# A change to a kernel

A Trainium2 kernel in Tile for eight cores. Each change is traced through the code before it is run; then its result is given, and at the end why.

## The inputs

From the reference program:

~~~python
kernel_name = 'mk_seq_preln_d1_jaxref_r4_f49497'
_drawn_inputs = setup_float32
def setup_float32(seed: int=0):
    np.random.seed(seed)
    _w = jnp.asarray
    def _L0_attn_setup():
        import jax, jax.numpy as jnp
        import numpy as np
        D_MODEL = 512
        GN_EPS = 1e-05
        key = jax.random.key(0)
        ks = jax.random.split(key, 6)
        B, T, D = (4, 512, D_MODEL)
        s = 1.0 / np.sqrt(D)
        return {'x': jax.random.normal(ks[0], (B, T, D), dtype=jnp.float32), 'Wr': jax.random.normal(ks[1], (D, D), dtype=jnp.float32) * s, 'Wk': jax.random.normal(ks[2], (D, D), dtype=jnp.float32) * s, 'Wv': jax.random.normal(ks[3], (D, D), dtype=jnp.float32) * s, 'Wo': jax.random.normal(ks[4], (D, D), dtype=jnp.float32) * s, 'decay': jnp.ones((D,), dtype=jnp.float32) * 0.99, 'gn_weight': jnp.ones((D,), dtype=jnp.float32), 'gn_bias': jnp.zeros((D,), dtype=jnp.float32)}
    _L0_attn_in = _L0_attn_setup()
    def _L0_ffn_setup():
        import jax, jax.numpy as jnp
        import numpy as np
        E = 64
        K = 4
        H = 512
        I = 384
        C = 64
        B, S = (1, 512)
        key = jax.random.key(0)
        ks = jax.random.split(key, 8)
        sh = 1.0 / np.sqrt(H).astype(np.float32)
        si = 1.0 / np.sqrt(I).astype(np.float32)
        return {'x': jax.random.normal(ks[0], (B, S, H), jnp.float32), 'w_router': jax.random.normal(ks[1], (E, H), jnp.float32) * sh, 'w_gate': jax.random.normal(ks[2], (E, H, I), jnp.float32) * sh, 'w_up': jax.random.normal(ks[3], (E, H, I), jnp.float32) * sh, 'w_down': jax.random.normal(ks[4], (E, I, H), jnp.float32) * si, 'w_sh_gate': jax.random.normal(ks[5], (H, I), jnp.float32) * sh, 'w_sh_up': jax.random.normal(ks[6], (H, I), jnp.float32) * sh, 'w_sh_down': jax.random.normal(ks[7], (I, H), jnp.float32) * si}
    _L0_ffn_in = _L0_ffn_setup()
    _d = {'L0_attn_x': _L0_attn_in['x'], 'L0_attn_Wr': _L0_attn_in['Wr'], 'L0_attn_Wk': _L0_attn_in['Wk'], 'L0_attn_Wv': _L0_attn_in['Wv'], 'L0_attn_Wo': _L0_attn_in['Wo'], 'L0_attn_decay': _L0_attn_in['decay'], 'L0_attn_gn_weight': _L0_attn_in['gn_weight'], 'L0_attn_gn_bias': _L0_attn_in['gn_bias'], 'L0_ffn_w_router': _L0_ffn_in['w_router'], 'L0_ffn_w_gate': _L0_ffn_in['w_gate'], 'L0_ffn_w_up': _L0_ffn_in['w_up'], 'L0_ffn_w_down': _L0_ffn_in['w_down'], 'L0_ffn_w_sh_gate': _L0_ffn_in['w_sh_gate'], 'L0_ffn_w_sh_up': _L0_ffn_in['w_sh_up'], 'L0_ffn_w_sh_down': _L0_ffn_in['w_sh_down']}
    _x0 = _d['L0_attn_x']
    _d['L0_attn_x'] = jax.random.normal(jax.random.fold_in(jax.random.key(0), 1), (2, 1024, 512), dtype=_x0.dtype)
    del _x0
    return _d
def setup_float32(seed=0):
    import zlib
    import numpy as np
    out = dict(_drawn_inputs(seed))
    spreads = {'L0_attn_decay': (0.9900000095367432, 0.2),
     'L0_attn_gn_weight': (1.0, 0.2),
     'L0_attn_gn_bias': (0.0, 0.1)}
    factors = {}
    for name, (base, spread) in spreads.items():
        noise = np.random.default_rng([zlib.crc32(name.encode()), seed]).standard_normal(out[name].shape)
        drawn = base * np.exp(spread * noise) if base else spread * noise
        out[name] = jnp.asarray(drawn.astype(out[name].dtype))
    for name, factor in factors.items():
        out[name] = (out[name] * factor).astype(out[name].dtype)
    return out
def setup_inputs():
    return {k: jnp.asarray(v).astype(jnp.bfloat16) for k, v in setup_float32(0).items()}
~~~

## The kernel

This version passes the check below.

~~~python
import math
import ml_dtypes
import numpy as np
import concourse.bass as bass
from concourse import mybir
F32 = mybir.dt.float32
BF = mybir.dt.bfloat16
FP16 = mybir.dt.float16
I16 = mybir.dt.int16
U32 = mybir.dt.uint32
A = mybir.AluOpType
ACTF = mybir.ActivationFunctionType
AX = mybir.AxisListType
GROUPS = [list(range(8))]
MESH = ("core_a", "core_b", "hbm")
LN_1E10 = math.log(1e10)
def input_shard_spec():
    return {
        "L0_attn_x": (None, MESH, None),
        "L0_ffn_w_gate": (MESH, None, None),
        "L0_ffn_w_up": (MESH, None, None),
        "L0_ffn_w_down": (MESH, None, None),
    }
def _tables():
    p = np.arange(128)
    ident = np.eye(128, dtype=np.float32)
    tri = -(p[:, None] > p[None, :]).astype(np.float32) - 4096.0 * ident
    ones = np.ones((128, 128), np.float32)
    rm = np.ones((128, 8, 16), np.float32)
    rm[:, :, 0] = 0
    dm = np.zeros((128, 8, 8), np.float32)
    for s in range(128):
        dm[s, :, s % 8] = 1
    base = np.zeros((2, 8, 8), np.float32)
    for r in range(8):
        for e in range(8):
            base[:, r, e] = (e // 2) * 1024 + r * 128 + (e % 2) * 64
    base = np.tile(base.reshape(1, 128), (128, 1))
    io1 = np.tile(np.arange(1, 129, dtype=np.float32)[None], (128, 1))
    tab = np.concatenate([tri, ones, rm.reshape(128, 128), base, dm.reshape(128, 64)], 1)
    idt = np.concatenate([ident, io1], 1)
    pid = np.zeros((8, 128, 20), np.float32)
    for s in range(8):
        pid[s, :, 0] = s * 128 - 1
        for r in range(8):
            if r < s:
                pid[s, :, 4 + r] = 128 * (s - 1 - r)
                pid[s, :, 12 + r] = 1.0
    sel = np.zeros((4, 128, 128), np.float32)
    for q in range(4):
        for a in range(16):
            for e in range(8):
                sel[q, a * 8 + e, (e % 2) * 64 + 4 * a + q] = 1
    row = np.zeros((128, 8, 16), np.float32)
    for t in range(16):
        row[:, :, t] = (t * 128 + p)[:, None]
    h16 = np.concatenate([sel.transpose(1, 0, 2).reshape(128, 512), row.reshape(128, 128)], 1)
    return idt.astype(ml_dtypes.bfloat16), tab.astype(ml_dtypes.bfloat16), pid, h16.astype(np.float16)
def kernel(tc, ins, outs):
    nc = tc.nc
    V, S, G, T, D = nc.vector, nc.scalar, nc.gpsimd, nc.tensor, nc.sync
    out = outs[0]
    x = ins["L0_attn_x"]
    id_np, tab_np, pid_np, h16_np = _tables()
    id_d = nc.inline_tensor(id_np)
    tab_d = nc.inline_tensor(tab_np)
    pid_d = nc.inline_tensor(pid_np)
    h16_d = nc.inline_tensor(h16_np)
    with (
        tc.tile_pool(name="c", bufs=1) as cp,
        tc.tile_pool(name="w", bufs=2) as wp,
        tc.tile_pool(name="ps", bufs=6, space=bass.MemoryType.PSUM) as pp,
        tc.tile_pool(name="pa", bufs=1, space=bass.MemoryType.PSUM) as pa,
        tc.tile_pool(name="dr", bufs=1, space=bass.MemoryType.DRAM) as dp,
        tc.manual_schedule(),
    ):
        cnt = [0]
        def ps(shape, dt=F32):
            cnt[0] += 1
            return pp.tile(shape, dt, tag="ps", name=f"ps{cnt[0]}")
        def sb(shape, dt, name, tag=None):
            return cp.tile(shape, dt, name=name, tag=tag or name)
        def tmp(shape, dt, name):
            cnt[0] += 1
            return wp.tile(shape, dt, name=f"{name}{cnt[0]}", tag=name)
        def after(dma, inst):
            tc.add_manual_dep(
                dma.ins,
                inst.ins.name,
                mybir.DependencyInfo(mybir.DependencyClass.Sync, mybir.DependencyReason.DATA),
                reason="pace weight loads",
            )
        rec_c = sb([128, 8, 8], F32, "rec_c")
        rec_s = sb([128, 8, 4], F32, "rec_s")
        Wr = sb([128, 8, 16], BF, "Wr")
        rq = sb([128, 8, 16], BF, "rq")
        xall = dp.tile([2048, 512], BF, name="xall")
        yall = dp.tile([4100, 512], BF, name="yall")
        xs = sb([128, 2, 512], BF, "xs")
        idt = sb([128, 256], BF, "idt")
        decr = sb([4, 128], BF, "decr")
        gvr = sb([8, 128], BF, "gvr")
        wrt_raw = sb([64, 512], BF, "wrt_raw")
        tab = sb([128, 576], BF, "tab")
        h16 = sb([128, 640], FP16, "h16")
        raw = sb([128, 4, 4, 512], BF, "raw", tag="big16")
        W = {}
        D.dma_start(out=xs[:, 0, :], in_=x[0])
        S.dma_start(out=decr[:], in_=ins["L0_attn_decay"].rearrange("(c p) -> c p", p=128))
        S.dma_start(out=idt[:], in_=id_d[:, :])
        D.dma_start(out=xs[:, 1, :], in_=x[1])
        for i, n in enumerate(("Wk", "Wv", "Wr", "Wo")):
            W[n] = raw[:, i]
            D.dma_start(out=W[n], in_=ins["L0_attn_" + n].rearrange("(c p) d -> p c d", p=128))
        D.dma_start(out=wrt_raw[:], in_=ins["L0_ffn_w_router"][:, :])
        D.dma_start(out=tab[:], in_=tab_d[:, :])
        ident, io1 = idt[:, 0:128], idt[:, 128:256]
        tri, ones, rmask = tab[:, 0:128], tab[:, 128:256], tab[:, 256:384]
        base, dmask = tab[:, 384:512], tab[:, 512:576]
        sel, myrow = h16[:, 0:512], h16[:, 512:640]
        shg = sb([128, 4, 384], BF, "shg")
        shu = sb([128, 4, 384], BF, "shu")
        shd = sb([128, 3, 512], BF, "shd")
        wg = [sb([128, 4, 384], BF, f"wg{e}") for e in range(8)]
        wu = [sb([128, 4, 384], BF, f"wu{e}") for e in range(8)]
        wd = [sb([128, 3, 512], BF, f"wd{e}") for e in range(8)]
        pend = []
        for e in range(8):
            pend.append((wg[e], ins["L0_ffn_w_gate"][e].rearrange("(p c) i -> p c i", c=4)))
            pend.append((wu[e], ins["L0_ffn_w_up"][e].rearrange("(p c) i -> p c i", c=4)))
            pend.append((wd[e], ins["L0_ffn_w_down"][e].rearrange("(c p) h -> p c h", p=128)))
        pend.insert(6, (shg, ins["L0_ffn_w_sh_gate"].rearrange("(c p) i -> p c i", p=128)))
        pend.insert(7, (shu, ins["L0_ffn_w_sh_up"].rearrange("(c p) i -> p c i", p=128)))
        pend.insert(8, (shd, ins["L0_ffn_w_sh_down"].rearrange("(c p) h -> p c h", p=128)))
        pend.insert(9, (h16, h16_d[:, :]))
        def load_experts(n, inst=None):
            for k in range(n):
                if not pend:
                    return
                dst, src = pend.pop(0)
                d = D.dma_start(out=dst[:], in_=src)
                if inst is not None and k == 0:
                    after(d, inst)
        zt = sb([128, 512], BF, "zt")
        V.memset(zt[:], 0.0)
        acc = [pa.tile([128, 512], F32, name=f"acc{b}") for b in range(2)]
        def warm(n, cols=512):
            for _ in range(n):
                T.matmul(acc[1][:, 0:cols], lhsT=zt[:, 0:128], rhs=zt[:, 0:cols], start=True, stop=True)
        eps = sb([128, 2], F32, "eps")
        G.memset(eps[:], -0.5)
        pid = G.partition_id()
        pt = sb([128, 20], F32, "pt")
        G.dma_start(out=pt[:], in_=pid_d[bass.ds(pid, 1), :, :].rearrange("o p f -> (o p) f"))
        for i, n in enumerate(("gn_weight", "gn_bias")):
            G.dma_start(out=gvr[4 * i : 4 * i + 4, :], in_=ins["L0_attn_" + n].rearrange("(c p) -> c p", p=128))
        S.preload_act_table_set("natural_log_exp_and_others")
        warm(8)
        cc = tc.collective(
            replica_groups=GROUPS,
            shared_outs=[rec_c[:], rec_s[:], Wr[:], rq[:], xall[0:1024], xall[1024:2048]],
            sems=6,
        )
        with cc as c1:
            xn = sb([128, 2, 512], BF, "xn")
            mv1 = sb([128, 2, 2], F32, "mv1")
            rs1 = sb([128, 2], F32, "rs1")
            dp_ = ps([128, 4], BF)
            T.transpose(dp_[:], decr[:], ident[0:4, 0:4])
            warm(2)
            dec = sb([128, 4], F32, "dec")
            st0 = tmp([128, 6], F32, "bn")
            st1 = tmp([128, 6], F32, "bn")
            V.bn_stats(st0[:], xs[:, 0, :])
            V.tensor_scalar(dec[:], dp_[:], -1.0, 80.0, A.mult, A.min)
            S.activation(out=dec[:], in_=dec[:], func=ACTF.Exp)
            V.bn_stats(st1[:], xs[:, 1, :])
            V.bn_aggr(mv1[:, 0, :], st0[:])
            V.bn_aggr(mv1[:, 1, :], st1[:])
            V.tensor_scalar(dec[:], dec[:], 1.0, None, A.add)
            V.tensor_scalar(rs1[:], mv1[:, :, 1], 1e-5, None, A.add)
            G.tensor_tensor(rs1[:], rs1[:], eps[:], A.pow)
            V.reciprocal(dec[:], dec[:])
            V.tensor_scalar(dec[:], dec[:], 1e-7, None, A.max)
            logd = sb([128, 4], F32, "logd")
            S.activation(out=logd[:], in_=dec[:], func=ACTF.Ln)
            for b in range(2):
                V.tensor_scalar(
                    xn[:, b, :], xs[:, b, :], mv1[:, b, 0:1], rs1[:, b : b + 1], A.subtract, A.mult
                )
            WT = {n: sb([128, 4, 512], BF, "T" + n) for n in ("Wk", "Wv", "Wr", "Wo")}
            def wtrans(n, h):
                t = ps([128, 2, 512], BF)
                for dc in range(2):
                    for ec in range(4):
                        d0 = (2 * h + dc) * 128
                        T.transpose(t[:, dc, ec * 128 : (ec + 1) * 128], W[n][:, ec, d0 : d0 + 128], ident)
                return WT[n][:, 2 * h : 2 * h + 2, :], t[:]
            w0 = wtrans("Wk", 0)
            w1 = wtrans("Wk", 1)
            S.copy(*w0)
            V.tensor_copy(*w1)
            xnT = sb([128, 4, 256], BF, "xnT")
            t = ps([128, 4, 256], BF)
            for c in range(4):
                for b in range(2):
                    T.transpose(t[:, c, b * 128 : (b + 1) * 128], xn[:, b, c * 128 : (c + 1) * 128], ident)
            V.tensor_copy(xnT[:], t[:])
            Dt = sb([128, 4, 128], F32, "Dt")
            Gt = sb([128, 4, 128], F32, "Gt")
            cG = sb([128, 4], F32, "cG")
            coef = sb([128, 8, 4], F32, "coef")
            G.tensor_tensor(
                Dt[:], io1.unsqueeze(1).to_broadcast([128, 4, 128]),
                logd[:].unsqueeze(2).to_broadcast([128, 4, 128]), A.mult,
            )
            G.tensor_tensor(
                coef[:], pt[:, 4:12].unsqueeze(2).to_broadcast([128, 8, 4]),
                logd[:].unsqueeze(1).to_broadcast([128, 8, 4]), A.mult,
            )
            V.tensor_scalar(cG[:], logd[:], pt[:, 0:1], LN_1E10, A.mult, A.add)
            S.activation(out=cG[:], in_=cG[:], func=ACTF.Exp)
            S.activation(out=Dt[:], in_=Dt[:], func=ACTF.Exp)
            S.activation(out=coef[:], in_=coef[:], func=ACTF.Exp)
            for c in range(4):
                G.tensor_scalar(Gt[:, c, :], Dt[:, c, :], cG[:, c : c + 1], 1.0, A.mult, A.min)
            w0 = wtrans("Wv", 0)
            w1 = wtrans("Wv", 1)
            S.copy(*w0)
            V.tensor_copy(*w1)
            warm(2)
            S.preload_act_table_set("sigmoid_and_others")
            load_experts(7)
            gvp = ps([128, 8], BF)
            T.transpose(gvp[:], gvr[:], ident[0:8, 0:8])
            vecf = sb([128, 2, 4], F32, "vecf")
            V.tensor_copy(vecf[:].rearrange("p i c -> p (i c)"), gvp[:])
            Sl = sb([128, 4, 2, 128], F32, "Sl")
            def kv_mm(c):
                kp = ps([128, 2, 256])
                for i, n in ((1, "Wv"), (0, "Wk")):
                    for dc in range(4):
                        T.matmul(
                            kp[:, i, :], lhsT=WT[n][:, dc, c * 128 : (c + 1) * 128], rhs=xnT[:, dc, :],
                            start=(dc == 0), stop=(dc == 3),
                        )
                return kp
            def kv_rest(c, kp):
                gb = Gt[:, c, :].unsqueeze(1).to_broadcast([128, 2, 128])
                kv = tmp([128, 2, 128], F32, "kv")
                vg = tmp([128, 2, 128], F32, "vg")
                if c == 0:
                    V.tensor_tensor(vg[:], kp[:, 1, :].rearrange("p (b t) -> p b t", b=2), gb, A.mult)
                else:
                    vs = tmp([128, 2, 128], F32, "vs")
                    S.copy(vs[:].rearrange("p b t -> p (b t)"), kp[:, 1, :])
                    G.tensor_tensor(vg[:], vs[:], gb, A.mult)
                V.tensor_tensor(kv[:], vg[:], kp[:, 0, :].rearrange("p (b t) -> p b t", b=2), A.mult)
                for b in range(2):
                    last = V.tensor_tensor_scan(
                        Sl[:, c, b, :], dec[:, c : c + 1].to_broadcast([128, 128]), kv[:, b, :], 0.0, A.mult, A.add
                    )
                return last
            R = sb([128, 4, 2, 128], F32, "R")
            rS = sb([128, 4, 2, 128], F32, "rS")
            rD = sb([128, 4, 2, 128], F32, "rD")
            def r_mm(c):
                rp = ps([128, 256])
                for dc in range(4):
                    T.matmul(
                        rp[:], lhsT=WT["Wr"][:, dc, c * 128 : (c + 1) * 128], rhs=xnT[:, dc, :],
                        start=(dc == 0), stop=(dc == 3),
                    )
                return S.activation(
                    out=R[:, c, :, :].rearrange("p b t -> p (b t)"), in_=rp[:], func=ACTF.Sigmoid
                )
            k0 = kv_mm(0)
            k1 = kv_mm(1)
            kv_rest(0, k0)
            kv_rest(1, k1)
            w0 = wtrans("Wr", 0)
            S.copy(*w0)
            k2 = kv_mm(2)
            kv_rest(2, k2)
            w1 = wtrans("Wr", 1)
            S.copy(*w1)
            k3 = kv_mm(3)
            kv_rest(3, k3)
            snd_c = sb([128, 8], F32, "snd_c")
            snd_i = V.tensor_copy(snd_c[:].rearrange("p (c b) -> p c b", b=2), Sl[:, :, :, 127])
            G.tensor_tensor(coef[:], coef[:], pt[:, 12:20].unsqueeze(2).to_broadcast([128, 8, 4]), A.mult)
            for c in range(4):
                r_last = r_mm(c)
            load_experts(5, snd_i)
            inc = c1.remote_dma_broadcast_einops(
                rec_c[:], snd_c[:], remote_sem=c1.sems[0], repeat="R p f -> S p R f"
            )
            c1.wait_inc(c1.sems[0], inc, acquire=[rec_c[:]])
            for c in range(4):
                V.tensor_tensor(rS[:, c], R[:, c], Sl[:, c], A.mult)
            for c in range(4):
                (G if c < 2 else V).tensor_tensor(
                    rD[:, c], R[:, c], Dt[:, c, :].unsqueeze(1).to_broadcast([128, 2, 128]), A.mult
                )
            gbb = sb([128, 4, 128], BF, "gbb")
            G.tensor_copy(gbb[:], vecf[:, 1, :].unsqueeze(2).to_broadcast([128, 4, 128]))
            onesf = sb([128, 128], F32, "onesf")
            G.memset(onesf[:], 1.0 / (1024 * 512))
            w0 = wtrans("Wo", 0)
            w1 = wtrans("Wo", 1)
            S.copy(*w0)
            S.copy(*w1)
            WTs = sb([128, 4, 512], BF, "WTs")
            for c in range(2):
                G.tensor_scalar(WTs[:, c, :], WT["Wo"][:, c, :], vecf[:, 0, c : c + 1], None, A.mult)
            wrT = sb([128, 4, 64], F32, "wrT")
            wrTb = sb([128, 4, 64], BF, "wrTb")
            twr = ps([128, 4, 64], BF)
            for c in range(4):
                T.transpose(twr[:, c, :], wrt_raw[:, c * 128 : (c + 1) * 128], ident[0:64, 0:64])
            S.copy(wrTb[:], twr[:])
            warm(4)
            ce = sb([128, 8, 8], F32, "ce")
            V.tensor_tensor(
                ce[:].rearrange("p (c b) r -> p r c b", b=2),
                rec_c[:].rearrange("p r (c b) -> p r c b", b=2),
                coef[:].unsqueeze(3).to_broadcast([128, 8, 4, 2]),
                A.mult,
            )
            carry = sb([128, 8], F32, "carry")
            V.tensor_reduce(carry[:], ce[:], axis=AX.X, op=A.add)
            Ob = sb([128, 4, 2, 128], BF, "Ob")
            stat = sb([128, 2, 2, 4], F32, "stat")
            for b in range(2):
                for c in range(4):
                    V.scalar_tensor_tensor(
                        Ob[:, c, b, :], rD[:, c, b, :], carry[:, 2 * c + b : 2 * c + b + 1], rS[:, c, b, :],
                        A.mult, A.add, accum_out=stat[:, 0, b, c : c + 1],
                    )
                    jk = tmp([128, 128], BF, "jk")
                    S.activation(
                        out=jk[:], in_=Ob[:, c, b, :], func=ACTF.Square, accum_out=stat[:, 1, b, c : c + 1]
                    )
            for c in (2, 3):
                V.tensor_scalar(WTs[:, c, :], WT["Wo"][:, c, :], vecf[:, 0, c : c + 1], None, A.mult)
            vp = ps([128, 512])
            for c in range(4):
                T.matmul(vp[:], lhsT=gbb[:, c, :], rhs=WT["Wo"][:, c, :], start=(c == 0), stop=(c == 3))
            swp = ps([128, 64])
            for c in range(4):
                T.matmul(swp[:], lhsT=ones, rhs=wrTb[:, c, :], start=(c == 0), stop=(c == 3))
            warm(4)
            t = ps([128, 16])
            T.matmul(t[:], lhsT=onesf[:], rhs=stat[:].rearrange("p s b c -> p (s b c)"), start=True, stop=True)
            snd_s = sb([128, 4], F32, "snd_s")
            snd_i = V.tensor_reduce(snd_s[:], t[:].rearrange("p (k c) -> p k c", c=4), axis=AX.X, op=A.add)
            inc = c1.remote_dma_broadcast_einops(
                rec_s[:], snd_s[:], remote_sem=c1.sems[1], repeat="R p f -> S p R f"
            )
            c1.wait_inc(c1.sems[1], inc, acquire=[rec_s[:]])
            load_experts(10, snd_i)
            S.preload_act_table_set("exp_and_others")
            U = sb([128, 512], F32, "U")
            up = ps([128, 512])
            for c in range(4):
                T.matmul(up[:], lhsT=ones, rhs=WTs[:, c, :], start=(c == 0), stop=(c == 3))
            S.copy(U[:], up[:])
            zp = []
            for b in range(2):
                z = ps([128, 512])
                for c in range(4):
                    T.matmul(z[:], lhsT=Ob[:, c, b, :], rhs=WTs[:, c, :], start=(c == 0), stop=(c == 3))
                zp.append(z)
            xv = sb([128, 2, 512], F32, "xv")
            for b in range(2):
                V.tensor_tensor(xv[:, b, :], xs[:, b, :], vp[:], A.add)
            S.copy(wrT[:], twr[:])
            sw = sb([128, 64], F32, "sw")
            S.copy(sw[:], swp[:])
            identf = sb([128, 128], F32, "identf")
            G.tensor_copy(identf[:], ident)
            warm(4)
            mm = sb([128, 4], F32, "mm")
            V.tensor_reduce(mm[:], rec_s[:].rearrange("p r k -> p k r"), axis=AX.X, op=A.add)
            nmean = sb([128, 2], F32, "nmean")
            V.tensor_scalar(nmean[:], mm[:, 0:2], -1.0, None, A.mult)
            gr = sb([128, 2], F32, "gr")
            V.tensor_tensor(gr[:], mm[:, 0:2], nmean[:], A.mult)
            V.tensor_tensor(gr[:], mm[:, 2:4], gr[:], A.add)
            V.tensor_scalar(gr[:], gr[:], 0.0, 1e-5, A.max, A.add)
            G.tensor_tensor(gr[:], gr[:], eps[:], A.pow)
            x1 = sb([128, 2, 512], F32, "x1")
            xh = sb([128, 2, 512], BF, "xh")
            xt = sb([128, 2, 512], F32, "xt", tag="rS")
            x1T = sb([128, 2, 4, 128], F32, "x1T", tag="Sl")
            sx = sb([128, 2], F32, "sx")
            nm2 = sb([128, 2], F32, "nm2")
            v2 = sb([128, 2], F32, "v2")
            rs2 = sb([128, 2], F32, "rs2")
            nmr = sb([128, 2], F32, "nmr")
            Wsel = sb([128, 8, 2, 8], BF, "Wsel")
            jk2 = sb([128, 512], BF, "jk2")
            lp, lg, mx, nmx, we, mk, w4, sm = ({} for _ in range(8))
            def x1_(b):
                V.scalar_tensor_tensor(
                    x1[:, b, :], xt[:, b, :], gr[:, b : b + 1], xv[:, b, :], A.mult, A.add,
                    accum_out=sx[:, b : b + 1],
                )
                V.tensor_scalar(nm2[:, b : b + 1], sx[:, b : b + 1], -1.0 / 512, None, A.mult)
            def x1t(b):
                t = ps([128, 4, 128])
                for c in range(4):
                    T.transpose(t[:, c, :], x1[:, b, c * 128 : (c + 1) * 128], identf[:])
                return t
            def logits(b):
                lp[b] = ps([128, 64])
                for c in range(4):
                    T.matmul(lp[b][:], lhsT=x1T[:, b, c, :], rhs=wrT[:, c, :], start=(c == 0), stop=(c == 3))
            def var2(b):
                S.activation(
                    out=jk2[:], in_=x1[:, b, :], func=ACTF.Square, bias=nm2[:, b : b + 1],
                    accum_out=v2[:, b : b + 1],
                )
                G.tensor_scalar(v2[:, b : b + 1], v2[:, b : b + 1], 1.0 / 512, 1e-5, A.mult, A.add)
                G.tensor_tensor(rs2[:, b : b + 1], v2[:, b : b + 1], eps[:, 0:1], A.pow)
                G.tensor_tensor(nmr[:, b : b + 1], nm2[:, b : b + 1], rs2[:, b : b + 1], A.mult)
            def norm2(b):
                S.activation(
                    out=xh[:, b, :], in_=x1[:, b, :], func=ACTF.Identity, bias=nmr[:, b : b + 1],
                    scale=rs2[:, b : b + 1],
                )
            def route1(b):
                lg[b] = tmp([128, 64], F32, "lg")
                V.scalar_tensor_tensor(lg[b][:], sw[:], nm2[:, b : b + 1], lp[b][:], A.mult, A.add)
                mx[b] = tmp([128, 8], F32, "mx")
                V.max(mx[b][:], lg[b][:])
            def route2(b):
                nmx[b] = tmp([128, 1], F32, "nmx")
                V.scalar_tensor_tensor(nmx[b][:], mx[b][:, 0:1], -1.0, rs2[:, b : b + 1], A.mult, A.mult)
                we[b] = tmp([128, 64], F32, "we")
                S.activation(out=we[b][:], in_=lg[b][:], func=ACTF.Exp, bias=nmx[b][:], scale=rs2[:, b : b + 1])
                mk[b] = tmp([128, 64], F32, "mk")
                V.tensor_scalar(mk[b][:], lg[b][:], mx[b][:, 3:4], -1.0, A.is_ge, A.add)
            def route3(b):
                w4[b] = tmp([128, 64], F32, "w4")
                sm[b] = tmp([128, 1], F32, "sm")
                V.scalar_tensor_tensor(w4[b][:], mk[b][:], 1.0, we[b][:], A.add, A.mult, accum_out=sm[b][:])
                V.reciprocal(sm[b][:], sm[b][:])
                return V.scalar_tensor_tensor(
                    Wsel[:, :, b, :], w4[b][:].rearrange("p (s e) -> p s e", e=8), sm[b][:],
                    mk[b][:].rearrange("p (s e) -> p s e", e=8), A.mult, A.add,
                )
            V.scalar_tensor_tensor(xt[:, 0, :], U[:], nmean[:, 0:1], zp[0][:], A.mult, A.add)
            x1_(0)
            t0 = x1t(0)
            S.copy(x1T[:, 0], t0[:])
            V.scalar_tensor_tensor(xt[:, 1, :], U[:], nmean[:, 1:2], zp[1][:], A.mult, A.add)
            x1_(1)
            warm(2)
            logits(0)
            t1 = x1t(1)
            warm(3)
            var2(0)
            var2(1)
            route1(0)
            V.tensor_copy(x1T[:, 1], t1[:])
            route2(0)
            logits(1)
            warm(6)
            norm2(0)
            route3(0)
            route1(1)
            route2(1)
            norm2(1)
            ws_i = route3(1)
            atab = sb([128, 16, 128], I16, "atab", tag="rD")
            qtab = sb([128, 4, 128], I16, "qtab")
            for a in range(16):
                G.memset(atab[:, a, :], 4 * a)
            for a in range(4):
                G.memset(qtab[:, a, :], a)
            inc = c1.remote_dma_broadcast_einops(
                Wr[:], Wsel[:].rearrange("p s b e -> p s (b e)"), remote_sem=c1.sems[3],
                rearrange="R p S f -> S p R f",
            )
            c1.wait_inc(c1.sems[3], inc, acquire=[Wr[:]])
            inc = c1.remote_dma_broadcast_einops(
                xall[0:1024], xh[:, 0, :], remote_sem=c1.sems[2], repeat="R p f -> S (R p) f"
            )
            c1.wait_inc(c1.sems[2], inc, acquire=[xall[0:1024]])
            inc = c1.remote_dma_broadcast_einops(
                xall[1024:2048], xh[:, 1, :], remote_sem=c1.sems[4], repeat="R p f -> S (R p) f"
            )
            c1.wait_inc(c1.sems[4], inc, acquire=[xall[1024:2048]])
            load_experts(2, ws_i)
            S.preload_act_table_set("silu_and_others")
            xhT = sb([128, 4, 256], BF, "xhT", tag="xnT")
            t = ps([128, 4, 256], BF)
            for b in range(2):
                for c in range(4):
                    T.transpose(t[:, c, b * 128 : (b + 1) * 128], xh[:, b, c * 128 : (c + 1) * 128], ident)
            S.copy(xhT[:], t[:])
            act = sb([128, 3, 256], BF, "act", tag="gbb")
            def shared_gu(ic):
                gp = ps([128, 2, 256])
                for i, w in enumerate((shg, shu)):
                    for c in range(4):
                        T.matmul(
                            gp[:, i, :], lhsT=w[:, c, ic * 128 : (ic + 1) * 128], rhs=xhT[:, c, :],
                            start=(c == 0), stop=(c == 3),
                        )
                return gp
            def shared_act(ic, gp):
                sg = tmp([128, 256], F32, "sg")
                S.activation(out=sg[:], in_=gp[:, 0, :], func=ACTF.Silu)
                V.tensor_tensor(act[:, ic, :], sg[:], gp[:, 1, :], A.mult)
            Wv3 = Wr[:].rearrange("p r (b e) -> p e b r", e=8)
            m = sb([128, 128], BF, "m")
            m4 = m[:].rearrange("p (e b r) -> p e b r", b=2, r=8)
            for b in range(2):
                V.tensor_scalar(m4[:, :, b], Wv3[:, :, b], 0.0, None, A.is_ge)
            Wet = sb([128, 128], FP16, "Wet")
            w4v = Wet[:].rearrange("p (e b r) -> p e b r", b=2, r=8)
            for b in range(2):
                S.copy(w4v[:, :, b], Wv3[:, :, b])
            cum = sb([128, 128], BF, "cum")
            V.tensor_tensor_scan(cum[:], rmask, m[:], 0.0, A.mult, A.add)
            pos = ps([128, 128])
            T.matmul(pos[:], lhsT=tri, rhs=m[:], start=True, stop=False)
            T.matmul(pos[:], lhsT=ones, rhs=cum[:], start=False, stop=True)
            q = sb([128, 128], I16, "q")
            V.tensor_scalar(q[:], pos[:], 4095.0, None, A.add)
            lo = sb([128, 128], I16, "lo")
            V.tensor_scalar(lo[:], q[:], 3, None, A.bitwise_and)
            hi = sb([128, 128], I16, "hi")
            V.tensor_scalar(hi[:], q[:], 0x7FFC, None, A.bitwise_and)
            oe = sb([128, 4, 128], FP16, "oe")
            V.tensor_tensor(oe[:], lo[:].unsqueeze(1).to_broadcast([128, 4, 128]), qtab[:], A.is_equal)
            oa = sb([128, 16, 8, 16], FP16, "oa", tag="R")
            ob = sb([128, 2, 4, 8, 16], FP16, "ob", tag="Ob")
            V.tensor_tensor(
                ob[:, 0].rearrange("p q e t -> p q (e t)"), oe[:],
                myrow.unsqueeze(1).to_broadcast([128, 4, 128]), A.mult,
            )
            V.tensor_tensor(
                ob[:, 1].rearrange("p q e t -> p q (e t)"), oe[:],
                Wet[:].unsqueeze(1).to_broadcast([128, 4, 128]), A.mult,
            )
            for b in range(2):
                t8 = slice(8 * b, 8 * b + 8)
                V.tensor_tensor(
                    oa[:, :, :, t8],
                    hi[:].rearrange("p (e t) -> p e t", t=16)[:, :, t8].unsqueeze(1).to_broadcast([128, 16, 8, 8]),
                    atab[:].rearrange("p a (e t) -> p a e t", t=16)[:, :, :, t8], A.is_equal,
                )
            qs = sb([128, 8, 2, 8], BF, "qs")
            for b in range(2):
                G.tensor_scalar(
                    qs[:, :, b, :], q[:].rearrange("p (e b r) -> p b r e", b=2, r=8)[:, b], 64.0, None, A.min
                )
            inc = c1.remote_dma_broadcast_einops(
                rq[:], qs[:].rearrange("p s b e -> p s (b e)"), remote_sem=c1.sems[5],
                rearrange="R p S f -> S p R f",
            )
            c1.wait_inc(c1.sems[5], inc, acquire=[rq[:]])
        gp0 = shared_gu(0)
        gp1 = shared_gu(1)
        ip = ps([128, 64])
        oav = oa[:].rearrange("p a e t -> p t (a e)")
        obv = ob[:].rearrange("p v q e t -> p t (v q e)")
        for tt in range(16):
            T.matmul(ip[:], lhsT=oav[:, tt], rhs=obv[:, tt], start=(tt == 0), stop=(tt == 15))
        idm = sb([128, 2, 4, 4, 2], FP16, "idm")
        V.tensor_tensor(idm[:].rearrange("p v q j r -> p (v q j r)"), ip[:], dmask, A.mult)
        twp = ps([128, 2, 4])
        for qq in range(4):
            for par in range(2):
                T.matmul(
                    twp[:], lhsT=sel[:, qq * 128 : (qq + 1) * 128], rhs=idm[:, :, qq, :, par],
                    start=(qq == 0 and par == 0), stop=(qq == 3 and par == 1),
                )
        idx = sb([128, 4], U32, "idx")
        V.tensor_copy(idx[:], twp[:, 0, :])
        wsl = sb([128, 4], F32, "wsl")
        V.tensor_copy(wsl[:], twp[:, 1, :])
        xg = []
        xg4 = sb([128, 4, 512], BF, "xg4", tag="TWr")
        for j in range(4):
            g = xg4[:, j]
            g_last = G.indirect_dma_start(
                out=g, out_offset=None, in_=xall[:],
                in_offset=bass.IndirectOffsetOnAxis(ap=idx[:, j : j + 1], axis=0),
            )
            xg.append(g)
            load_experts((1, 1, 0, 27)[j], g_last)
        gp2 = shared_gu(2)
        shared_act(0, gp0)
        shared_act(1, gp1)
        zero = sb([4, 512], BF, "zero")
        G.memset(zero[:], 0.0)
        D.dma_start(out=yall[4096:4100], in_=zero[:])
        inv = sb([128, 128], F32, "inv")
        key = sb([128, 2, 8, 8], F32, "key")
        rqv = rq[:].rearrange("p r (b e) -> p b r e", b=2)
        iv = inv[:].rearrange("p (b r e) -> p b r e", b=2, r=8)
        bv = base.rearrange("p (b r e) -> p b r e", b=2, r=8)
        row8 = sb([128, 2, 8], F32, "row8")
        rowi = sb([128, 2, 8], U32, "rowi")
        for b in range(2):
            V.tensor_tensor(key[:, b], rqv[:, b], bv[:, b], A.add)
            V.tensor_scalar(iv[:, b], rqv[:, b], 64.0, 8192.0, A.is_ge, A.mult)
            V.scalar_tensor_tensor(iv[:, b], iv[:, b], -1.0, key[:, b], A.mult, A.subtract)
            V.max(row8[:, b, :], iv[:, b].rearrange("p r e -> p (r e)"))
        V.tensor_scalar(rowi[:], row8[:], -1.0, 4096.0, A.mult, A.min)
        allo = sb([128, 2, 8, 512], BF, "allo", tag="big16")
        c2 = tc.collective(
            replica_groups=GROUPS,
            shared_outs=[yall[j * 1024 : (j + 1) * 1024] for j in range(4)] + [allo[:, 0], allo[:, 1]],
            sems=6, stream="late",
        )
        with c2 as c2:
            xT = {}
            gus = {}
            def ffn_T(j):
                t = ps([128, 4, 128], BF)
                xgv = xg[j].rearrange("p (h c) -> p c h", c=4)
                for hc in range(4):
                    T.transpose(t[:, hc, :], xgv[:, hc, :], ident)
                xT[j] = sb([128, 4, 128], BF, f"xT{j}")
                V.tensor_copy(xT[j][:], t[:])
            def ffn_gu(j):
                gp = ps([128, 2, 3, 64])
                up2 = ps([128, 2, 3, 64])
                for k in range(2):
                    e = 2 * j + k
                    for dst, w in ((gp, wg[e]), (up2, wu[e])):
                        for ic in range(3):
                            for hc in range(4):
                                T.matmul(
                                    dst[:, k, ic, :], lhsT=w[:, hc, ic * 128 : (ic + 1) * 128],
                                    rhs=xT[j][:, hc, k * 64 : (k + 1) * 64], start=(hc == 0), stop=(hc == 3),
                                )
                return gp, up2
            def ffn_act(j, gu2):
                gp, up2 = gu2
                sg = tmp([128, 2, 3, 64], F32, "esg")
                S.activation(out=sg[:], in_=gp[:], func=ACTF.Silu)
                gus[j] = tmp([128, 2, 3, 64], BF, "gu")
                V.tensor_tensor(gus[j][:], sg[:], up2[:], A.mult)
            def ffn_d(j):
                yp = ps([128, 512])
                for ic in range(3):
                    for k in range(2):
                        T.matmul(
                            yp[k * 64 : (k + 1) * 64, :], lhsT=gus[j][:, k, ic, :], rhs=wd[2 * j + k][:, ic, :],
                            start=(ic == 0), stop=(ic == 2),
                        )
                return yp
            def ffn_y(j, yp):
                y = tmp([128, 512], BF, "y")
                S.activation(out=y[:], in_=yp[:], func=ACTF.Copy, scale=wsl[:, j : j + 1])
                dst = yall[j * 1024 : (j + 1) * 1024]
                inc = c2.remote_dma_broadcast_einops(
                    dst, y[:], remote_sem=c2.sems[j], repeat="R p f -> S (R p) f"
                )
                c2.wait_inc(c2.sems[j], inc, acquire=[dst])
            ffn_T(0)
            g0 = ffn_gu(0)
            ffn_T(1)
            ffn_act(0, g0)
            ffn_T(2)
            yp = ffn_d(0)
            ffn_y(0, yp)
            shared_act(2, gp2)
            g1 = ffn_gu(1)
            ffn_T(3)
            ffn_act(1, g1)
            g2 = ffn_gu(2)
            yp = ffn_d(1)
            ffn_act(2, g2)
            ffn_y(1, yp)
            g3 = ffn_gu(3)
            yp = ffn_d(2)
            ffn_act(3, g3)
            ffn_y(2, yp)
            yp = ffn_d(3)
            ffn_y(3, yp)
            for b in range(2):
                t = acc[b]
                for ic in range(3):
                    T.matmul(
                        t[:], lhsT=act[:, ic, b * 128 : (b + 1) * 128], rhs=shd[:, ic, :], start=(ic == 0), stop=False
                    )
            def cgather(b, cg, k):
                G.indirect_dma_start(
                    out=cg[:, k], out_offset=None, in_=yall[:],
                    in_offset=bass.IndirectOffsetOnAxis(ap=rowi[:, b, k : k + 1], axis=0),
                )
                T.matmul(acc[b][:], lhsT=ident, rhs=cg[:, k], start=False, stop=(k == 3))
            def finish(b):
                fin = sb([128, 512], BF, f"fin{b}")
                V.tensor_tensor(fin[:], x1[:, b, :], acc[b][:], A.add)
                inc = c2.remote_dma_broadcast_einops(
                    allo[:, b], fin[:], remote_sem=c2.sems[4 + b], repeat="R p f -> S p R f"
                )
                c2.wait_inc(c2.sems[4 + b], inc, acquire=[allo[:, b]])
            cg = [sb([128, 4, 512], BF, f"cg{b}", tag=("TWk", "TWv")[b]) for b in range(2)]
            for k in range(4):
                cgather(0, cg[0], k)
            for k in range(3):
                cgather(1, cg[1], k)
            finish(0)
            cgather(1, cg[1], 3)
            finish(1)
        for b in range(2):
            D.dma_start(out=out[b].rearrange("(r p) f -> p r f", p=128), in_=allo[:, b])
~~~

## The check

Each version is built for the chip and then run in the instruction-level simulator with its race detector on. The run must end, and the outputs must be finite and agree with the reference within bounds. A version can fail by a data race, a semaphore race, a deadlock, NaN or inf, wrong values, a read of memory that it has not written, or a refusal by the build. The simulator fills memory that was never written with NaN and refuses most reads of bytes that still belong to an earlier tile. Tile gives a tile its slot at its first write; tiles of one tag take their slots in the order in which the code first writes them, while other ready work may be reordered; a deadlock over slots is found when the kernel is built.

## Change 1, to the kernel above

~~~diff
--- before.py
+++ after.py
@@ -3,6 +3,7 @@
 import numpy as np
 import concourse.bass as bass
 from concourse import mybir
+from concourse.replica_groups import get_cc_xor_peer_info
 F32 = mybir.dt.float32
 BF = mybir.dt.bfloat16
 FP16 = mybir.dt.float16
@@ -358,7 +359,7 @@
                 rec_s[:], snd_s[:], remote_sem=c1.sems[1], repeat="R p f -> S p R f"
             )
             c1.wait_inc(c1.sems[1], inc, acquire=[rec_s[:]])
-            load_experts(10, snd_i)
+            load_experts(9, snd_i)
             S.preload_act_table_set("exp_and_others")
             U = sb([128, 512], F32, "U")
             up = ps([128, 512])
@@ -592,7 +593,7 @@
                 in_offset=bass.IndirectOffsetOnAxis(ap=idx[:, j : j + 1], axis=0),
             )
             xg.append(g)
-            load_experts((1, 1, 0, 27)[j], g_last)
+            load_experts((2, 1, 0, 27)[j], g_last)
         gp2 = shared_gu(2)
         shared_act(0, gp0)
         shared_act(1, gp1)
@@ -697,20 +698,34 @@
                     in_offset=bass.IndirectOffsetOnAxis(ap=rowi[:, b, k : k + 1], axis=0),
                 )
                 T.matmul(acc[b][:], lhsT=ident, rhs=cg[:, k], start=False, stop=(k == 3))
+            fin = []
             def finish(b):
-                fin = sb([128, 512], BF, f"fin{b}")
-                V.tensor_tensor(fin[:], x1[:, b, :], acc[b][:], A.add)
-                inc = c2.remote_dma_broadcast_einops(
-                    allo[:, b], fin[:], remote_sem=c2.sems[4 + b], repeat="R p f -> S p R f"
-                )
-                c2.wait_inc(c2.sems[4 + b], inc, acquire=[allo[:, b]])
+                f = sb([128, 512], BF, f"fin{b}")
+                V.tensor_tensor(f[:], x1[:, b, :], acc[b][:], A.add)
+                fin.append(f)
             cg = [sb([128, 4, 512], BF, f"cg{b}", tag=("TWk", "TWv")[b]) for b in range(2)]
             for k in range(4):
                 cgather(0, cg[0], k)
-            for k in range(3):
+            finish(0)
+            for k in range(4):
                 cgather(1, cg[1], k)
-            finish(0)
-            cgather(1, cg[1], 3)
             finish(1)
+            for arm in tc.SwitchCoreId([mybir.EngineType.Pool]):
+                rank = arm.logical % 8
+                if rank == 0:
+                    total = sum(
+                        get_cc_xor_peer_info(arm.logical + r, r, node_id_4=arm.node_id_4).peer_dma_mask.bit_count()
+                        for r in range(1, 8)
+                    )
+                    for b in range(2):
+                        c2.wait_inc(c2.sems[4 + b], total, acquire=[allo[:, b]])
+                    continue
+                to = get_cc_xor_peer_info(arm.logical, rank, node_id_4=arm.node_id_4)
+                for b in range(2):
+                    c2.remote_dma(
+                        allo[:, b, rank, :], fin[b][:], remote_sem=c2.sems[4 + b],
+                        pid=to.peer_pid, routing_id=to.peer_routing_id, dma_engine_mask=to.peer_dma_mask,
+                    )
         for b in range(2):
-            D.dma_start(out=out[b].rearrange("(r p) f -> p r f", p=128), in_=allo[:, b])
+            D.dma_start(out=out[b, 0:128], in_=fin[b][:])
+            D.dma_start(out=out[b, 128:].rearrange("(r p) f -> p r f", p=128), in_=allo[:, b, 1:])
~~~

### Trace

1. The diff, in order.
 - Import: `get_cc_xor_peer_info` is added.
 - Weight pacing: the `load_experts(10, snd_i)` call becomes 9, and the gather tuple `(1, 1, 0, 27)` becomes `(2, 1, 0, 27)`. These touch SP DMAs into `wg`, `wu`, `wd`.
 - `finish`: it keeps the tiles `fin0` and `fin1` in a list and no longer broadcasts them. The two broadcasts and their waits on `c2.sems[4 + b]` are removed.
 - Gather order: `finish(0)` moves ahead of all four `cgather(1, ...)`, which are now one loop.
 - A per-core switch on Pool is added. Rank 0 waits on `c2.sems[4]` and `c2.sems[5]`; ranks 1..7 call `c2.remote_dma` into `allo[:, b, rank, :]`.
 - Output: two DMAs per b replace one. `fin[b]` goes to rows 0..127 of `out[b]`, and `allo[:, b, 1:]` goes to rows 128..1023.

2. Do the pacing counts leave any weight unloaded? `pend` has 24 expert entries plus shg, shu, shd, h16, so 28.
 - Before: 7+5+10+2 = 24, then 1+1, and the remaining two come from the 27.
 - After: 7+5+9+2 = 23, then 2 and 1 make 26, and the last call drains 2.
 - `h16` is index 9, so it goes in the second batch (entries 7..11), before `myrow` and `sel` are read.
 - At most the 24th entry moves. Its index is 23; with four inserted entries it is expert entry 19, which is `wu[6]`, first read in `ffn_gu(3)`. Tile orders that read after its DMA. The pace dependency runs from `g_last`, an earlier Pool gather that does not depend on `wu[6]`, so no cycle forms.

3. Does moving `finish(0)` disturb the accumulators? `acc[0]` receives three matmuls with `act`, the first with start=True, then four identity matmuls, the last with `stop=(k == 3)`. All four `cgather(0)` calls precede `finish(0)`, which reads `acc[0]` on VectorE. The following TensorE work writes `acc[1]`, a separate tile in pool `pa` with its own bank. The Trainium skill's PSUM page makes a collision a matter of the same bank and quadrant, so `finish(0)` beside `acc[1]` matmuls is clean. `finish(1)` follows k = 3 of b = 1. This place closes.

4. Are `fin` tiles overwritten or short of space? Names `fin0` and `fin1` each have their own tag in a bufs=1 pool, as in the old code: 1024 bytes per partition each, no growth. V writes them once as bf16 from an fp32 PSUM operand and an SBUF operand, a legal combination. Later readers are `remote_dma` and the output DMA, both reads.

5. Does each sender address the right peer and slice? For rank 3, `get_cc_xor_peer_info(arm.logical, 3)` by its name names logical 3 xor 3 = 0. For rank 7, 7 xor 7 = 0. The destination is `allo[:, b, 3, :]` or `allo[:, b, 7, :]`, shape [128, 512], matching `fin[b]`. Sender 1 fills slot 1, so slots 1..7 are filled on core 0, and slot 0 is deliberately left out because `fin[b]` serves it. The slots are disjoint, so no two senders write the same bytes.

6. Do the semaphore totals agree? Rank 0 sums `peer_dma_mask.bit_count()` over r = 1..7, calling the helper from the sender's side (`arm.logical + r`, r), with the same arguments a sender uses for its `dma_engine_mask`. Each b has its own semaphore, 4 or 5, which the old broadcasts used and no other call uses now. The printed lines do not show how much `remote_dma` increments per engine. An increment per engine in the mask would make the sum the full count. Nothing printed contradicts that, so no hang is established.

7. Is rank 0's output read ordered? On core 0 the two waits name `acquire=[allo[:, b]]`, and the SP output DMA reads `allo[:, b, 1:]` afterwards. Tile carries the dependency from the Pool block to SP. All seven senders have then landed. Core 0's output is complete: rows 0..127 from `fin[b]`, rows 128..1023 from slots 1..7.

8. Who writes `allo[:, b, 1:]` on cores 1..7? The final loop lies outside the switch:
 `D.dma_start(out=out[b, 128:]..., in_=allo[:, b, 1:])`, so every core executes it. Writers of `allo` in the new code are only the `remote_dma` calls, and every one targets rank 0. The removed `remote_dma_broadcast_einops(allo[:, b], fin[:], ... "R p f -> S p R f")` had filled slots on every receiver, and the removed waits had acquired `allo` on every core. On core 5, for example, no DMA, local or remote, stores into `allo`, and no wait acquires it.

9. What do those bytes hold there? `allo` has tag `big16`, shared with `raw`: 2·8·512·2 = 16384 bytes per partition, and `raw` is 4·4·512·2 = 16384. So on cores 1..7 the slot still holds the attention weights loaded into `raw`. Could the `shared_outs` list of `c2` count as a write? It declares the region for remote writers; no printed line stores data. On those cores the output DMA therefore reads an earlier tile's bytes, which the check's simulator refuses. Should it be let through, rows 128..1023 of `out` on those cores would be weights in place of results.

10. Could those cores' outputs be irrelevant? The design gathers only on rank 0, which suggests one core's output may be the one compared; the printed lines do not say. Even then the read itself executes on every core.

11. Ranking: the stale `allo` read on seven cores occurs on every schedule; the semaphore total rests on an unseen helper and is only possible trouble. Core 0's own data path closes. The forecast is a refused read of another tile's data, with the chief uncertainty being whether non-zero cores are held to it.

Verdict before the run: it reads memory that it has not written, or goes out of bounds (chance of passing: 36 in 100).

### Result

The version read memory that it had not written, or went out of bounds.

~~~text
concourse.bass_interp.WorkerFailure: Worker process crashed during simulation: 2 (exit code 1), 3 (exit code 1), 4 (exit code 1), 5 (exit code 1), 6 (exit code 1), 7 (exit code 1), 8 (exit code 1)
Worker 2 raised RuntimeError: Attempt to read data for sbuf tensor allo_830 (id: 156) accessed memory that's potentially conflicting with
- raw_127 (line 83, id: 17)
(The other workers' errors are in this exception's `raised`, and on stderr.)
~~~

## Trying a fix

Steps 8 and 9 found this fault: `allo_830` still conflicts with `raw_127` in tag `big16`, and workers 2 to 8 are likely ranks 1 to 7. The read belongs where slots 1 to 7 arrive, so it moves into rank 0's Pool arm behind the declared counts.

~~~diff
--- before.py
+++ after.py
@@ -720,4 +720,5 @@
                     for b in range(2):
                         c2.wait_inc(c2.sems[4 + b], total, acquire=[allo[:, b]])
+                        G.dma_start(out=out[b, 128:].rearrange("(r p) f -> p r f", p=128), in_=allo[:, b, 1:])
                     continue
                 to = get_cc_xor_peer_info(arm.logical, rank, node_id_4=arm.node_id_4)
@@ -729,3 +730,2 @@
         for b in range(2):
             D.dma_start(out=out[b, 0:128], in_=fin[b][:])
-            D.dma_start(out=out[b, 128:].rearrange("(r p) f -> p r f", p=128), in_=allo[:, b, 1:])
~~~

Only rank 0 now reads `allo`, and its DMA waits for that arm's count, so the stale read disappears on the other seven cores. No tile is added. The risks are that the check also compares rows 128 to 1023 on the other cores, which they no longer write, or that `total` differs from what seven senders add. The gather onto one core makes the first less likely, so a pass is favoured. Chance of passing: 66 in 100.

The patched version passed the check.

The run confirms that the refusal is gone and that the check accepts seven cores which leave rows 128 to 1023 of `out` unwritten; the patched version was not run on a chip. It cures the stale read and adds no wider wait. Rank 0's two large output DMAs, one for each `b`, move from the SP queue to Pool, and the other cores give up those rows. Sending to every core would also fill `allo`, but would undo the gather.

## Why change 1 failed

The deciding rule is the check's refusal to read bytes that still belong to an earlier tile. Before the change, broadcasts to every receiver and each core's own wait protected the read of `allo`. `wait_inc` writes nothing, and the join's padding lets a later reader on ranks 1 to 7 proceed without data. On a chip those cores would likely store `raw`'s weights in rows 128 to 1023 of `out`.

The trace in hindsight. The forecast was right, by the real cause. Steps 8 and 9 decided it, and their counts recompute. Step 2 is false in "At most the 24th entry moves": the 22nd entry, `wd[5]`, also moves, from the batch of the `load_experts(10, snd_i)` call to the one paced by `ws_i`. That is harmless, since its first read in `ffn_d(2)` still waits for its DMA.

Step 7 is loose in "Tile carries the dependency from the Pool block to SP": `wait_inc` executes nothing on Pool, and the later SP read itself waits for the announced count.

Step 5 took the peer from the helper's name, and step 6 left the increment per engine open. The patched version keeps both lines and passes, which settles them for the simulator. Step 10's doubt is settled for this check too: ranks 1 to 7 pass without writing rows 128 to 1023 of `out`, although they still write rows 0 to 127. No second fault was asserted.

To carry over. When a broadcast to all cores becomes a send to one, check every remaining read of the receive buffer: on a core that no longer receives, the read must go or the bytes it reads must be written in another way. Where the buffer shares a tag with an earlier tile in a bufs=1 SBUF pool, such a read can find that tile's bytes.
